# A change to a kernel

A Trainium2 kernel in raw Bass. Each change is traced through the code before it is run; then its result is given, and at the end why.

## The inputs

The reference program's inputs, by name, type and shape:

~~~text
L0_attn_h: float32 [2, 2048, 256]
L0_attn_gamma: float32 [256]
L0_attn_beta: float32 [256]
L0_attn_Wq: float32 [256, 1024]
L0_attn_bq: float32 [1024]
L0_attn_Wk: float32 [256, 1024]
L0_attn_bk: float32 [1024]
L0_attn_Wv: float32 [256, 1024]
L0_attn_bv: float32 [1024]
L0_attn_Wo: float32 [1024, 256]
L0_attn_bo: float32 [256]
L0_ffn_w_gate: int32 [768, 256]
L0_ffn_w_up: int32 [768, 256]
L0_ffn_w_down: int32 [256, 768]
~~~

## The kernel

This version passes the check below. Parts that the changes do not touch are left out, as marked.

~~~python
from contextlib import ExitStack
import concourse.bass as bass
from concourse import mybir
ALU = mybir.AluOpType
ACT = mybir.ActivationFunctionType
AX = mybir.AxisListType
F32 = mybir.dt.float32
F32R = mybir.dt.float32r
BF16 = mybir.dt.bfloat16
I32 = mybir.dt.int32
P = 128
BATCH, SEQ, DM = 2, 2048, 256
HEADS, DK = 16, 64
HALF = DK // 2
HID = 768
PAIRS = HEADS // 2
TT = SEQ // P
KC = DM // P
MC = HID // P
QK = 2 * P
TG = 4
GROUPS = TT // TG
NB = 512
BLOCKS = SEQ // NB
OC = HEADS * DK // P
SCALE = DK ** -0.5
DEQ = 1.0 / 127.0
EPS = 1e-5
MASKED = -1e30
UNITS = [(b, j, max(0, j - 4 * b) * P) for b in range(BLOCKS) for j in range(4 * b + 4)]
NU = len(UNITS)
MUNITS = [(t, c, min(NB, (t + 1) * P - c * NB)) for t in range(TT) for c in range(t // 4 + 1)]
NM = len(MUNITS)
GU = 2
NG = NU // GU
AHEAD = 18
SLOTS = 5
CHUNKS = BATCH * GROUPS
HALF_TILES = TG // 2
# ... lines 40 to 52 left out
V_PIECES = {it: {} for it in range(2 * PAIRS)}
for it in range(4):
    V_PIECES[it] = {(g, 0): (TT + 4 * it + i, 4 * it + i) for i, g in enumerate(V_GROUPS)}
    V_PIECES[PAIRS + it] = {(g, 0): (3 * TT + 4 * it + i, 4 * it + i) for i, g in enumerate(V_GROUPS)}
for it, places in BACK_PLACES.items():
    V_PIECES[it] = {place: (2 * TT + 8 * (it - 6) + i, 8 * (it - 6) + i) for i, place in enumerate(places)}
WV_LOAD = {(0, 2): 2, (0, 5): 3, (5, 3): 4, (5, 6): 5, (8, 2): 6, (8, 5): 7}
WV_SPLIT = {(0, 4): 2, (0, 7): 3, (5, 5): 4, (5, 8): 5, (8, 4): 6, (8, 7): 7}
def v_stored_for(it, chunk):
    return 0 if it < 4 else TT * (it // 4 - 1) + 4 * (chunk + 1)
EVICTED = {(g + 1) % NG: blk for g, blk in SUMMED.items()}
M_COUNT = [1 if g in (1, 5, 11, 19) else 3 if g in (3, 8, 13, 15) else 2 for g in range(NG)]
PROLOGUE_MAXIMA = 12
FIRST_COUNT = [2, 2, 2, 3, 3, 2, 2, 3, 3, 3, 3]
BLOCK_ENDS = [(units_to(b + 1) - 1) // GU for b in range(BLOCKS)]
# ... lines 68 to 74 stand in the diff
    with ExitStack() as ctx:
        def sb(name, shape, dt):
            return ctx.enter_context(nc.sbuf_tensor(name, shape, dt))
        def sem(name):
            return ctx.enter_context(nc.semaphore(name))
        with nc.sbuf_tensor("o_first_hi", [P, OC * NB], F32R) as o_first_hi:
            pass
        cos_sb = sb("cos_sb", [P, SEQ], F32)
        sin_sb = sb("sin_sb", [P, SEQ], F32)
        id_f = sb("id_f", [P, P], F32)
        mask_b = sb("mask_b", [P, 4, P], BF16)
        id_b = sb("id_b", [P, DK], BF16)
        ones_r = sb("ones_r", [P, P], F32R)
        ones_f = sb("ones_f", [P, DK], F32)
        gam = sb("gam", [P, KC], F32)
        bet = sb("bet", [P, KC], F32)
        bo_sb = sb("bo_sb", [P, DM], F32)
        w_raw = sb("w_raw", [P, KC, 2, P], F32)
        b_qk = sb("b_qk", [P, 2, 2], F32)
        b_v = sb("b_v", [P, OC], F32)
        mc = sb("mc", [P, BLOCKS, TG, 2], F32)
        mpart = sb("mpart", [P, 2, 2, BLOCKS], F32)
        r_i = sb("r_i", [P, NB // 32], F32)
        stats = sb("stats", [P, BATCH * TT, 6], F32)
        mv = sb("mv", [P, BATCH * TT, 2], F32)
        std = sb("std", [P, BATCH * TT], F32)
        next_mean = sb("next_mean", [P, TT], F32)
        rstd = sb("rstd", [P, BATCH * TT], F32)
        ln_stat = sb("ln_stat", [P, TG, 6], F32)
        ln_mv = sb("ln_mv", [P, TG, 2], F32)
        ln_dev = sb("ln_dev", [P, TG], F32)
        ln_inv = sb("ln_inv", [P, TG], F32)
        pause = sb("pause", [P, 1], F32)
        pause_act = sb("pause_act", [P, 1], F32)
        with ExitStack() as ctx_attn:
            def sba(name, shape, dt):
                return ctx_attn.enter_context(nc.sbuf_tensor(name, shape, dt))
# ... lines 112 to 137 left out
        def split_sb(name, n):
            t = sb(name, [P, 2, n], F32R)
            return [t[:, 0, :], t[:, 1, :]]
        wo_raw = sb("wo_raw", [P, OC * DM], F32)
        silu_g = [wo_raw[:, 512 * i:512 * (i + 1)] for i in range(2)]
        hid_f = [wo_raw[:, 512 * i:512 * (i + 1)] for i in range(2, 4)]
        wo_raw = wo_raw[:, :]
        wo_hl = split_sb("wo_hl", OC * DM)
        with nc.sbuf_tensor("o_first_lo", [P, OC * NB], F32R) as o_first_lo:
            pass
        o_first = [o_first_hi[:, :], o_first_lo[:, :]]
        wg_raw = sb("wg_raw", [P, KC * HID], I32)[:, :]
        wu_raw = sb("wu_raw", [P, KC * HID], I32)[:, :]
        wd_raw = sb("wd_raw", [P, MC * DM], I32)[:, :]
        wg_hl = split_sb("wg_hl", KC * HID)
# ... lines 153 to 163 stand in the diff
        with ExitStack() as ctx_ps:
            s_ps = ctx_ps.enter_context(nc.psum_tensor("s_ps", [P, 4, NB], F32))
            m_ps = ctx_ps.enter_context(nc.psum_tensor("m_ps", [P, 2, NB], F32))
            o_ps = ctx_ps.enter_context(nc.psum_tensor("o_ps", [P, NB], F32))
            x_ps = ctx_ps.enter_context(nc.psum_tensor("x_ps", [P, NB], F32))
        qk_bank = [[m_ps[:, 0, :], m_ps[:, 1, :]], [s_ps[:, 0, :], s_ps[:, 1, :]], [x_ps[:, :], x_ps[:, :]]]
        v_bank = [x_ps[:, :], s_ps[:, 2, :]]
        a_bank = [s_ps[:, 3, :], o_ps[:, :]]
        gu_ps = ctx.enter_context(nc.psum_tensor("gu_ps", [P, 4, 512], F32))
        y_ps = ctx.enter_context(nc.psum_tensor("y_ps", [P, TG * DM], F32))[:, :]
        z_ps = ctx.enter_context(nc.psum_tensor("z_ps", [P, TG * DM], F32))[:, :]
# ... lines 175 to 178 left out
        h_in = [sem(f"h_in{g}") for g in range(CHUNKS)]
# ... lines 180 to 214 left out
        maxed = sem("maxed")
# ... lines 216 to 218 left out
        scored = sem("scored")
# ... lines 220 to 228 left out
        o_stored = sem("o_stored")
# ... lines 230 to 234 left out
        z_added = sem("z_added")
# ... lines 236 to 239 left out
        c_lo = sem("c_lo")
        y_done = sem("y_done")
# ... lines 242 to 255 left out
        hid_lo = sem("hid_lo")
        z_done = sem("z_done")
        tile_done = sem("tile_done")
        out_stored = sem("out_stored")
        FIRST, MIDDLE, SWITCH, LAST = "first", "middle", "switch", "last"
        def each_pair(engine, pair):
            kinds = {0: FIRST, PAIRS - 1: SWITCH, 2 * PAIRS - 1: LAST}
            for it in range(2 * PAIRS):
                pair(kinds.get(it, MIDDLE), it, it % 2, it % PAIRS, it // PAIRS)
        FINAL = 2 * PAIRS - 1
        def group_units(g):
            return range(GU * g, GU * g + GU)
        def group_maxima(kind, g):
            ns = range(AHEAD + sum(M_COUNT[:g]), AHEAD + sum(M_COUNT[:g + 1]))
            if kind is FIRST and ns[-1] < NM:
                return range(PROLOGUE_MAXIMA + sum(FIRST_COUNT[:g]), PROLOGUE_MAXIMA + sum(FIRST_COUNT[:g + 1]))
            return ns if kind is not LAST or ns[-1] < NM else []
        block = ctx.enter_context(nc.Block())
        @block.sync
        def _(sp):
            def load_input(batch, g):
                r0 = batch * SEQ + g * TG * P
                sp.dma_start(h_all[batch][:, TG * g:TG * (g + 1), :],
                             h[r0:r0 + TG * P, :].rearrange("(t p) d -> p t d", p=P))\
# ... lines 280 to 289 left out
            def load_v(it, c0, c1, done):
                here, cols = slice(TG * c0, TG * c1), slice(it % 4 * P, (it % 4 + 1) * P)
                sp.dma_start(v[it % 2][:, here, :], v_far[it // 4, here, :, cols].rearrange("t p n -> p t n"))\
# ... lines 293 to 298 left out
            def load_ffn(dst, src, k, done):
                sp.dma_start(dst.rearrange("p (k n) -> p k n", k=k),
                             src.rearrange("(k p) n -> p k n", p=P)).then_inc(done, 16)
# ... lines 302 to 304 left out
            def load_h(rows):
                sp.dma_start(h_g.rearrange("p (t d) -> p t d", t=TG),
                             h[bass.ds(rows, TG * P), :].rearrange("(t p) d -> p t d", p=P)).then_inc(hg_in, 16)
            def store_out(rows):
                sp.dma_start(out[bass.ds(rows, TG * P), :].rearrange("(t p) d -> p t d", p=P),
                             out_g.rearrange("p (t d) -> p t d", t=TG)).then_inc(out_stored, 16)
# ... lines 311 to 316 left out
            def store_attn(it, head_rows, batch, blk):
# ... lines 318 to 320 left out
                sp.dma_start(attn[bass.ds(head_rows, P), n0:n0 + NB], o_sum[:, :]).then_inc(o_stored, 16)
            def pair(kind, it, par, pr, batch):
                rows = (pr * P)
                for g in range(NG):
                    if (it, g) in HN_LOAD:
                        c = HN_LOAD[it, g]
                        here = slice(NB * c, NB * (c + 1))
# ... lines 328 to 330 left out
                        sp.dma_start(hn_back[:, :, here], hn_far[:, :, here]).then_inc(hn_in[c], 16)
                    if g == 2 and kind is not LAST:
# ... lines 333 to 337 left out
                    if g in PIECE and kind is not LAST:
# ... lines 339 to 351 left out
                    if g == 1 and kind is not FIRST:
                        turn = isinstance(pr, int) and pr == 0
                        store_attn(it - 1, (PAIRS - 1) * P if turn else (pr * P - P), batch - turn, BLOCKS - 1)
                    if g == 1 and kind is not LAST:
                        sp.wait_ge(pv_done, max(it * NG, 1))
                        if kind is not SWITCH:
                            if v_stored_for(it + 1, 2) > 0:
                                sp.wait_ge(v_stored, 16 * v_stored_for(it + 1, 2))
                            load_v(it + 1, 0, 3, v_in)
                    if g == 1 and kind is LAST:
                        sp.wait_ge(pv_done, it * NG)
                        sp.wait_ge(qk_lo, it * (2 * BLOCKS) + 2 * BLOCKS)
                        load_ffn(wo_raw, wo, OC, wo_in)
                        load_ffn(wg_raw, wgate_t, KC, cw_in)
                        load_ffn(wu_raw, wup_t, KC, cw_in)
# ... lines 367 to 372 stand in the diff
                        sp.wait_ge(c_lo, OC)
                        load_o(NB)
            load_input(0, 0)
            for dst, src in ((id_f[:, :], ident), (gam[:, :], gamma), (bet[:, :], beta)):
                sp.dma_start(dst, src).then_inc(ln_in, 16)
            load_w(0)
            load_input(0, 1)
            load_wv(0, wv_raw[:, :])
            load_wv(1, v_part[:, :])
# ... lines 382 to 384 left out
            for dst, src in ((sin_sb[:, :], sin), (cos_sb[:, :], cos),
# ... lines 386 to 388 left out
                sp.dma_start(dst, src).then_inc(const_in, 16)
# ... lines 390 to 398 left out
                    sp.wait_ge(v_done, t + 1)
                    sp.dma_start(v_far[0, t, :, :], v_parts[t % 4]).then_inc(v_put[t % 4], 16)
                if c == 1:
                    load_b(1, 1)
            for done in v_put:
                sp.wait_ge(done, 16 * BLOCKS)
            load_v(0, 0, 3, v_in)
            for c in range(BLOCKS):
                here = slice(NB * c, NB * (c + 1))
# ... lines 408 to 415 stand in the diff
            sp.wait_ge(c_lo, 2 * OC)
            load_o(2 * NB)
            sp.wait_ge(x_added, 2)
            load_h(2 * NB)
            for c in range(CHUNKS):
                if c + 3 < CHUNKS:
                    sp.wait_ge(c_lo, (c + 3) * OC)
                    load_o((c + 3) * NB)
                if c > 0:
                    sp.wait_ge(tile_done, c + 1)
                    store_out((c - 1) * NB)
                if c + 3 < CHUNKS:
                    sp.wait_ge(x_added, c + 3)
                    load_h((c + 3) * NB)
            for t in range(0, TG, HALF_TILES):
                sp.wait_ge(tile_done, CHUNKS + 1 + t // HALF_TILES)
                r0 = (CHUNKS - 1) * NB + t * P
                sp.dma_start(out[r0:r0 + HALF_TILES * P, :].rearrange("(t p) d -> p t d", p=P),
                             out_g[:, t * DM:(t + HALF_TILES) * DM].rearrange("p (t d) -> p t d", t=HALF_TILES))\
                  .then_inc(out_stored, 16)
            sp.wait_ge(w_in, 32 * (BATCH * PAIRS + 1))
            sp.wait_ge(b_in, 16 * (BATCH * PAIRS + 1))
            sp.wait_ge(out_stored, 16 * (CHUNKS + 1) + 16)
        @block.gpsimd
        def _(pool):
            pool.wait_ge(primed, 1)
            def rest_wv(n, raw):
                pool.wait_ge(wv_hi, n + 1)
                nc.gpsimd.tensor_tensor(wv_hl[:, 1, n, :], raw, wv_hl[:, 0, n, :].bitcast(F32),
                                        ALU.subtract).then_inc(wv_lo, 1)
            def rest(i):
                g, k = i // KC, i % KC
# ... lines 448 to 451 left out
            def remainders(c):
                here = slice(NB * c, NB * (c + 1))
                for a in range(2):
                    pool.wait_ge(qk_hi, 2 * c + a + 1)
                    nc.gpsimd.tensor_tensor(qk0[:, 2 + a, here], qc[:, c % 2, a, :], qk0[:, a, here].bitcast(F32),
                                            ALU.subtract).then_inc(qk_lo, 1)
            def pair(kind, it, par, pr, batch):
                for u in range(NU):
# ... lines 460 to 462 left out
                    pool.wait_ge(exped, it * NU + (u + 1))
                    if j <= 1 and (kind is not FIRST or blk >= 2):
                        pool.wait_ge(r_done, it * BLOCKS + (blk - 1))
                    for a in range(2):
                        sums = acc[:, blk % 2, a, q0:NB]
                        probs = pt[:, u % SLOTS, a, q0:NB]
                        if j == 0:
                            last = nc.gpsimd.tensor_tensor(acc[:, 0, a, 0:P], probs[:, 0:P],
                                                           ones_f[:, 0:1].broadcast_to([P, P]), ALU.mult)
                            if a == 1:
                                last.then_inc(summed, 1)
                        elif j == 1:
                            last = nc.gpsimd.tensor_tensor(sums, pt[:, (u - 1) % SLOTS, a, q0:NB], probs, ALU.add)
                            if a == 1:
                                last.then_inc(summed, 4 if blk > 0 else 3)
                        else:
                            pool.wait_ge(summed, it * (2 * NU) + (2 * u + a - 1))
# ... lines 480 to 490 left out
        def _(act):
# ... lines 492 to 496 left out
            def weights(n, first=False):
                act.wait_ge(w_in, n * 32 + 32)
                if not first:
# ... lines 500 to 509 left out
            def evict_o(n, blk):
                act.wait_ge(pv_done, n * NG + (BLOCK_ENDS[blk] + 1))
                act.wait_ge(o_stored, (n * BLOCKS + blk) * 16 + 16)
                nc.scalar.activation(o_sum[:, :], o_ps[:, :], ACT.Copy).then_inc(o_out, 1)
            def exp_unit(kind, it, u):
                blk, j, q0 = UNITS[u]
                if kind is not FIRST or u >= SLOTS:
                    act.wait_ge(pv_done, it * NG + ((u - SLOTS) // GU + 1))
                    act.wait_ge(summed, it * (2 * NU) + 2 * (u - SLOTS + 1))
                if kind is FIRST and u == 0:
                    act.wait_ge(a_turned, 2 * TURNS)
                act.wait_ge(scored, it * NU + (u + 1))
# ... lines 522 to 543 left out
            def attn_hi(c, k, dst=o_t):
                act.wait_ge(o_in, c * 16 + 16)
                if dst is o_t:
                    act.wait_ge(y_done, c)
                nc.scalar.activation(dst[0][:, 512 * k:512 * (k + 1)], o_raw[:, k, :], ACT.Identity, bias=b_v[:, k:k + 1])\
                  .then_inc(c_hi, 1)
            def split_ffn(n):
# ... lines 551 to 554 left out
                dst, raw = ((wo_hl, wo_raw), (wg_hl, wg_raw), (wu_hl, wu_raw), (wd_hl, wd_raw))[n]
                nc.scalar.activation(dst[0], raw, ACT.Copy).then_inc(cw_hi, 1)
            def pair(kind, it, par, pr, batch):
                for g in range(NG):
                    if g in EVICTED and (g != 1 or kind is not FIRST):
                        evict_o(it - 1 if g == 1 else it, EVICTED[g])
                    if g == 5 and kind is FIRST:
                        act.wait_ge(hn_stored, 16 * BLOCKS)
                    if g - 2 in PIECE and kind is not LAST:
# ... lines 564 to 567 left out
                    if g == 0 and kind is not LAST:
                        weights(it + 1)
                    if g in TURN_M and (g != NG - 1 or kind is not LAST):
# ... lines 571 to 577 left out
                    if g in FFN_SPLIT and kind is LAST:
                        split_ffn(FFN_SPLIT[g])
                    if g in OUT_SPLIT and kind is LAST:
                        for k in OUT_SPLIT[g]:
                            act.wait_ge(cw_lo, 4)
                            attn_hi(0, k, o_first)
# ... lines 584 to 614 left out
            weights(0, first=True)
# ... lines 616 to 634 left out
            next_rows(1)
            evict_v_first(3)
            rounded(2)
            shifts(0, 0)
            next_rows(2)
            next_rows(3)
            next_affine(0)
            next_affine(1)
            rounded(3)
# ... lines 644 to 650 stand in the diff
            def x1_in(c, keep, kept_before=True):
                for k in range(KC):
                    act.wait_ge(x_turned, c * KC + (k + 1))
                    nc.scalar.activation(x1_t[0][:, 512 * k:512 * (k + 1)], gu_bank[2 + k], ACT.Copy).then_inc(x_hi, 1)
                if kept_before:
                    act.wait_ge(z_added, c)
                nc.scalar.activation(x1_keep[keep], x1_g, ACT.Copy).then_inc(x_kept, 1)
            def hidden(c, ahead):
                if ahead is not None:
                    for k in range(EARLY):
                        attn_hi(ahead, k)
                for m in range(MC + 1):
                    if m < MC:
                        act.wait_ge(gate_up, c * MC + (m + 1))
                        if m >= 2:
                            act.wait_ge(hid_done, c * MC + (m - 1))
                        nc.scalar.activation(silu_g[m % 2], gu_bank[2 - 2 * (m % 2)], ACT.Silu, scale=DEQ)\
                          .then_inc(silu_done, 1)
                    if m >= 1:
                        act.wait_ge(hid_done, c * MC + m)
                        nc.scalar.activation(hid_t[0][:, 512 * (m - 1):512 * m], hid_f[(m - 1) % 2], ACT.Copy)\
                          .then_inc(hid_hi, 1)
                    if ahead is not None and EARLY + m < OC:
                        attn_hi(ahead, EARLY + m)
            def cycle(c, par, ahead=None):
                hidden(c, ahead)
                x1_in(c + 1, 1 - par)
                root(c * 2 + 1)
# ... lines 679 to 688 stand in the diff
                attn_hi(2, k)
            x1_in(1, 1, False)
            root(2)
            with act.Fori(0, (CHUNKS - 4) // 2) as two:
                cycle(two * 2 + 1, 1, two * 2 + 3)
                cycle(two * 2 + 2, 0, two * 2 + 4)
            cycle(CHUNKS - 3, 1, CHUNKS - 1)
            cycle(CHUNKS - 2, 0)
            hidden(CHUNKS - 1, None)
            for n in range(2 * CHUNKS - 2, 2 * CHUNKS + 1):
                root(n)
        @block.vector
        def _(dve):
            nc.vector.memset(ones_f[:, :], 1.0).then_inc(o_stored, 16)
            nc.vector.memset(ones_r[:, :].bitcast(F32), 1.0 / DK).then_inc(out_stored, 16)
            nc.vector.memset(mc[:, :, :, :], 0.0).then_inc(normed, 1)
            nc.vector.memset(r_i[:, :], 0.0).then_inc(tile_done, 1)
            nc.vector.memset(pause[:, :], 0.0).then_inc(z_added, 1)
# ... lines 707 to 738 left out
            def maximum(n, m):
                t, c, w = MUNITS[m]
                dve.wait_ge(m_scored, n * NM + (m + 1))
                parts = t // TG + 1
                dst = mc[:, t // TG, t % TG, :] if parts == 1 else mpart[:, t % 2, :, c]
                nc.vector.tensor_reduce(dst, m_ps[:, :, 0:w], AX.X, ALU.max, negate=True).then_inc(maxed, 1)
                if parts > 1 and c == parts - 1:
                    dve.wait_ge(maxed, n * NM + (m + 1))
# ... lines 747 to 767 left out
            def piece_lo(n, c, a, par):
                here = slice(NB * c, NB * (c + 1))
# ... lines 770 to 772 left out
                nc.vector.tensor_tensor(qk[par][:, 2 + a, here], qc[:, c % 2, a, :], qk[par][:, a, here].bitcast(F32),
# ... lines 774 to 788 left out
            def attn_lo(c, k, dst=o_t):
                here = slice(512 * k, 512 * (k + 1))
                dve.wait_ge(c_hi, c * OC + (k + 1))
                nc.vector.scalar_tensor_tensor(dst[1][:, here], o_raw[:, k, :], b_v[:, k:k + 1],
                                               dst[0][:, here].bitcast(F32), ALU.add, ALU.subtract)\
                  .then_inc(c_lo, 1)
            def split_ffn(n):
                dst, raw = ((wo_hl, wo_raw), (wg_hl, wg_raw), (wu_hl, wu_raw), (wd_hl, wd_raw))[n]
                dve.wait_ge(cw_hi, n + 1)
                nc.vector.tensor_tensor(dst[1], raw, dst[0].bitcast(F32), ALU.subtract).then_inc(cw_lo, 1)
            def pair(kind, it, par, pr, batch):
                for g in range(NG):
# ... lines 801 to 803 left out
                    if g - 1 in PIECE and kind is not LAST:
                        products(it + 1, *PIECE[g - 1], 1 - par, 2)
                    ms = group_maxima(kind, g)
                    for m in ms[:2]:
                        maximum(it, m) if m < NM else maximum(it + 1, m - NM)
                    if g - 2 in PIECE and kind is not LAST:
                        piece_lo(it + 1, *PIECE[g - 2], 1 - par)
                    if g == 1 and kind is not LAST:
# ... lines 812 to 820 left out
                    if g - 1 in PIECE and kind is not LAST:
                        turned_sum(it + 1, *PIECE[g - 1])
                    for m in ms[2:]:
                        maximum(it, m) if m < NM else maximum(it + 1, m - NM)
                    if g in FFN_SPLIT and kind is LAST:
                        split_ffn(FFN_SPLIT[g])
                    if g in OUT_SPLIT and kind is LAST:
                        for k in OUT_SPLIT[g]:
                            attn_lo(0, k, o_first)
            def next_lo(c, k):
                here = slice(NB * c, NB * (c + 1))
                dve.wait_ge(a_hi, TURNS + KC * c + (k + 1))
                nc.vector.tensor_tensor(hn[:, 1, k, here], hn_back[:, k, here], hn[:, 0, k, here].bitcast(F32),
# ... lines 834 to 877 left out
            def norm(x, n, rows_done, before=None, tiles=range(TG)):
                before, count = n * (2 * TG + 1) if before is None else before, len(tiles)
                for t in tiles:
                    nc.vector.bn_stats(ln_stat[:, t, :], x[:, t * DM:(t + 1) * DM]).then_inc(ln_stats, 1)
                dve.wait_ge(ln_stats, before + count)
                nc.vector.memset(pause[:, :], 0.0).then_inc(ln_stats, 1)
                for t in tiles:
# ... lines 885 to 890 left out
                for t in tiles:
                    nc.vector.tensor_scalar(x[:, t * DM:(t + 1) * DM], x[:, t * DM:(t + 1) * DM],
                                            ln_mv[:, t, 0:1], ln_inv[:, t:t + 1],
                                            ALU.subtract, ALU.mult).then_inc(rows_done, 1)
            def add_residual(c, first=False):
                dve.wait_ge(hg_in, c * 16 + 16)
                dve.wait_ge(y_done, c + 1)
                if not first:
                    dve.wait_ge(x_kept, c)
                    dve.wait_ge(x_turned, c * KC)
                nc.vector.scalar_tensor_tensor(x1_g, h_g, 2.0, y_ps, ALU.mult, ALU.add).then_inc(x_added, 1)
            def first_norm(c, n):
                dve.wait_ge(x_added, c + 1)
                x3 = x1_g.rearrange("p (t d) -> p t d", t=TG)
                nc.vector.tensor_tensor(x3, x3, bo_sb[:, :].unsqueeze(1).broadcast_to([P, TG, DM]),
                                        ALU.add).then_inc(x_biased, 1)
                dve.wait_ge(x_biased, c + 1)
                norm(x1_g, n, ln_rows)
            def x1_lo(c):
                for k in range(KC):
                    dve.wait_ge(x_hi, c * KC + (k + 1))
# ... lines 912 to 918 stand in the diff
                for m in range(MC + 1):
                    if m < MC:
                        dve.wait_ge(silu_done, c * MC + (m + 1))
                        if m >= 2:
                            dve.wait_ge(hid_hi, c * MC + (m - 1))
# ... lines 924 to 929 stand in the diff
                                                hid_t[0][:, 512 * (m - 1):512 * m].bitcast(F32), ALU.subtract)\
                          .then_inc(hid_lo, 1)
                    if ahead is not None and EARLY + m < OC:
                        attn_lo(ahead, EARLY + m)
            def second_norm(c, par, n):
                dve.wait_ge(z_done, c + 1)
                dve.wait_ge(x_kept, c + 1)
                dve.wait_ge(out_stored, c * 16 + 16)
                nc.vector.scalar_tensor_tensor(out_g, z_ps, DEQ, x1_keep[par], ALU.mult, ALU.add).then_inc(z_added, 1)
                dve.wait_ge(z_added, c + 2)
                norm(out_g, n, out_rows)
                dve.wait_ge(out_rows, c * TG + TG)
                nc.vector.memset(pause[:, :], 0.0).then_inc(tile_done, 1)
            def last_norm(half):
                c, before = CHUNKS - 1, (2 * CHUNKS - 1) * (2 * TG + 1)
                tiles = range(HALF_TILES * half, HALF_TILES * (half + 1))
                here = slice(tiles[0] * DM, (tiles[-1] + 1) * DM)
                dve.wait_ge(z_done, c + 1 + half)
                if half == 0:
                    dve.wait_ge(x_kept, c + 1)
                    dve.wait_ge(out_stored, c * 16 + 16)
                nc.vector.scalar_tensor_tensor(out_g[:, here], z_ps[:, here], DEQ, x1_keep[c % 2][:, here],
                                               ALU.mult, ALU.add).then_inc(z_added, 1)
                dve.wait_ge(z_added, c + 2 + half)
                norm(out_g, 2 * CHUNKS - 1 + half, out_rows, before + half * (2 * HALF_TILES + 1), tiles)
                dve.wait_ge(out_rows, c * TG + HALF_TILES * (half + 1))
                nc.vector.memset(pause[:, :], 0.0).then_inc(tile_done, 1)
            def cycle(c, par, ahead=None):
                hidden(c, ahead)
                x1_lo(c + 1)
                second_norm(c - 1, 1 - par, c * 2 + 1)
                if ahead is not None:
                    add_residual(c + 2)
# ... lines 963 to 973 stand in the diff
                attn_lo(2, k)
            x1_lo(1)
            add_residual(2)
            first_norm(2, 2)
            with dve.Fori(0, (CHUNKS - 4) // 2) as two:
                cycle(two * 2 + 1, 1, two * 2 + 3)
                cycle(two * 2 + 2, 0, two * 2 + 4)
            cycle(CHUNKS - 3, 1, CHUNKS - 1)
            cycle(CHUNKS - 2, 0)
            hidden(CHUNKS - 1, None)
            second_norm(CHUNKS - 2, 0, 2 * CHUNKS - 2)
# ... lines 985 to 987 left out
        def _(pe):
            def product(dst, lhs, rhs, first=True, last=True):
                nc.tensor.matmul(dst, lhs[0], rhs[0], start=first, stop=False)
                nc.tensor.matmul(dst, lhs[1], rhs[0], start=False, stop=False)
                return nc.tensor.matmul(dst, lhs[0], rhs[1], start=False, stop=last)
            halves = (slice(0, DK), slice(DK, P))
            def turn_input(i):
# ... lines 995 to 999 left out
                for j in range(TG):
                    last = nc.tensor.transpose(a_bank[i % 2][:, j * P:(j + 1) * P],
                                               h_all[batch][:, TG * g + j, k * P:(k + 1) * P], id_f[:, :])
                last.then_inc(a_turned, 1)
            def project(n, c, a, i):
                here = slice(NB * c, NB * (c + 1))
                if c == 0 and a == 0:
                    pe.wait_ge(w_lo, n + 1)
                for k in range(KC):
                    last = product(qk_bank[i][a], [w_hl[:, x, k, a * P:(a + 1) * P] for x in range(2)],
                                   [hn[:, x, k, here] for x in range(2)], first=(k == 0), last=(k == KC - 1))
                last.then_inc(qk_proj, 1)
            def project_v(n, t, bank):
                pe.wait_ge(wv_lo, KC * (n // TT + 1))
                here = slice(P * t, P * (t + 1))
                for k in range(KC):
                    last = product(bank, [hn[:, x, k, here] for x in range(2)], [wv_hl[:, x, k, :] for x in range(2)],
                                   first=(k == 0), last=(k == KC - 1))
                last.then_inc(v_proj, 1)
            def maxima(n, par, m):
# ... lines 1020 to 1023 left out
                q, k = slice(t * P, (t + 1) * P), slice(NB * c, NB * c + w)
                for a, rows in enumerate(halves):
                    last = nc.tensor.matmul(m_ps[:, a, 0:w], qk[par][rows, 0, q], qk[par][rows, 1, k],
                                            start=True, stop=not diag)
                if diag:
                    for x in range(2):
                        for a, rows in enumerate(halves):
                            last = nc.tensor.matmul(m_ps[:, a, w - P + DK * x:w - P + DK * (x + 1)],
                                                    mask_b[rows, 2 + x, :], id_b[rows, :], start=False, stop=x == 1)
                last.then_inc(m_scored, 1)
            def scores(kind, it, par, u):
                blk, j, q0 = UNITS[u]
                if kind is not FIRST or u >= 2:
                    pe.wait_ge(exped, it * NU + (u - 1))
# ... lines 1038 to 1040 left out
                q, k = slice(NB * blk + q0, NB * (blk + 1)), slice(j * P, (j + 1) * P)
# ... lines 1042 to 1050 left out
                for a, rows in enumerate(halves):
                    last = nc.tensor.matmul(dst[a], ones_r[rows, :], aux[rows, q0:NB], start=False, stop=not diag)
                if diag:
                    for x in range(2):
                        for a, rows in enumerate(halves):
                            last = nc.tensor.matmul(s_ps[:, two + a, q0 + DK * x:q0 + DK * (x + 1)],
                                                    mask_b[rows, x, :], id_b[rows, :], start=False, stop=x == 1)
                last.then_inc(scored, 1)
            def turn_maxima(n, blk):
                if blk == 0:
                    pe.wait_ge(maxed, n * NM + TG)
                else:
                    pe.wait_ge(m_rows, n * (TT - TG) + TG * blk)
                for t in range(TG):
                    for a, rows in enumerate(halves):
                        last = nc.tensor.matmul(x_ps[rows, t * P:(t + 1) * P], mc[:, blk, t, a:a + 1].broadcast_to([P, DK]),
                                                id_f[:, :], start=True, stop=True, skip_group_check=True)
                last.then_inc(m_turned, 1)
            def weigh(kind, it, par, g):
                for u in group_units(g):
                    blk, j, q0 = UNITS[u]
                    n = 4 * blk + 4
                    pe.wait_ge(exped, it * NU + (u + 1))
# ... lines 1074 to 1080 left out
                    for a, rows in enumerate(halves):
                        last = nc.tensor.matmul(o_ps[rows, q0:NB], v[par][:, j, rows], pt[:, u % SLOTS, a, q0:NB],
                                                start=(j == 0), stop=(j == n - 1), skip_group_check=True)
                last.then_inc(pv_done, 1)
            def sums(it, blk):
                pe.wait_ge(summed, it * (2 * NU) + 2 * units_to(blk + 1))
                for a, rows in enumerate(halves):
                    last = nc.tensor.matmul(x_ps[rows, :], ones_f[:, :], acc[:, blk % 2, a, :], start=True, stop=True)
                last.then_inc(r_done, 1)
            def pair(kind, it, par, pr, batch):
                nxt = kind is not LAST
                def shared_free(g, behind):
                    for place in range(2 * (NG * it + g) + behind - 1, -1, -1):
# ... lines 1094 to 1100 left out
                        if not late and b in PIECE and n < FINAL:
# ... lines 1102 to 1104 left out
                        if not late and b in TURN_M and (b < NG - 1 or n < FINAL):
# ... lines 1106 to 1115 left out
                for g in range(NG):
                    ms = group_maxima(kind, g)
                    us = group_units(g)
                    def some_maxima(which):
                        for m in which:
                            pe.wait_ge(maxed, it * NM + m)
                            maxima(it, par, m) if m < NM else maxima(it + 1, 1 - par, m - NM)
                    some_maxima(ms[:1])
                    scores(kind, it, par, us[0])
                    scores(kind, it, par, us[1])
                    some_maxima(ms[1:2])
                    if g in TURN_M and (g != NG - 1 or nxt):
                        shared_free(g, 0)
                        turn_maxima(it + 1 if g == NG - 1 else it, TURN_M[g])
                    if g in PIECE and kind is SWITCH:
                        pe.wait_ge(a_lo, TURNS + KC * (PIECE[g][0] + 1))
                    if g in PIECE and nxt:
                        shared_free(g, 0)
# ... lines 1134 to 1139 stand in the diff
                        weigh(kind, it - 1, 1 - par, NG - 1)
                    if g in SUMMED and (g > 0 or kind is not FIRST):
# ... lines 1142 to 1147 stand in the diff
                    pe.wait_ge(cos_done, 2 * (c - 1))
                for a in range(2):
                    project(0, c, a, c % 2)
            def project_v_first(t):
                if t >= 2:
                    pe.wait_ge(v_done, t - 1)
                project_v(t, t, v_bank[t % 2])
            def turn_chunk(c):
                for i in range(KC * c, KC * (c + 1)):
                    turn_input(i)
            def first_maximum(m):
                if m > 0:
                    pe.wait_ge(maxed, m)
# ... lines 1161 to 1174 left out
            for m in range(TG):
                first_maximum(m)
                project_v_first(3 * TG + m)
            pe.wait_ge(v_done, TT - 1)
            turn_maxima(0, 0)
            for m in range(TG, PROLOGUE_MAXIMA):
                first_maximum(m)
                turn_input(TURNS + m - TG)
            pe.wait_ge(a_affine, 2 * TURNS)
# ... lines 1184 to 1196 stand in the diff
                    for t in range(TG):
                        last = nc.tensor.transpose(gu_bank[2 + k][:, t * P:(t + 1) * P],
                                                   x1_g[:, t * DM + k * P:t * DM + (k + 1) * P], id_f[:, :])
                    last.then_inc(x_turned, 1)
            def ffn_up(c, first=False):
                pe.wait_ge(x_lo, c * KC + KC)
                for m in range(MC):
                    if not first or m >= 2:
                        pe.wait_ge(hid_done, c * MC + (m - 1))
                    for dst, w in ((gu_bank[2 - 2 * (m % 2)], wg_hl), (gu_bank[3 - 2 * (m % 2)], wu_hl)):
                        for k in range(KC):
                            last = product(dst, [x[:, k * HID + m * P:k * HID + (m + 1) * P] for x in w],
# ... lines 1209 to 1223 stand in the diff
                turn_x1(c + 1)
            def next_out(c):
                pe.wait_ge(c_lo, c * OC + 3 * OC)
                pe.wait_ge(x_added, c + 2)
                project_out(c + 2)
            def cycle(c, ahead):
                ffn_up(c)
# ... lines 1231 to 1244 stand in the diff
            project_out(1)
            ffn_down(0)
            next_turn(0)
            next_out(0)
            with pe.Fori(0, CHUNKS - 3) as c:
# ... lines 1250 to 1256 stand in the diff
           L0_attn_Wv, L0_attn_bv, L0_attn_Wo, L0_attn_bo, L0_ffn_w_gate, L0_ffn_w_up, L0_ffn_w_down):
    import ml_dtypes
    import numpy as np
    import concourse.bacc as bacc
    from concourse.bass_utils import run_bass_kernel_spmd
    theta = np.float32(1.0) / np.float32(10000.0) ** (np.arange(0, DK, 2, dtype=np.float32) / np.float32(DK))
    angle = np.arange(SEQ, dtype=np.float32)[:, None] * theta[None, :].astype(np.float32)
    rows = np.concatenate([angle.T] * 4)
    sign = np.where(np.arange(P)[:, None] % DK < HALF, np.float32(1), np.float32(-1))
# ... lines 1266 to 1271 left out
    bqk = with_first(np.stack([L0_attn_bq, L0_attn_bk]), P).reshape(2, PAIRS + 1, P).transpose(1, 2, 0)
    arrays = {
        "h": L0_attn_h, "gamma": np.reshape(L0_attn_gamma, (KC, P)).T, "beta": np.reshape(L0_attn_beta, (KC, P)).T,
        "wqkv": with_first(np.stack([L0_attn_Wq, L0_attn_Wk, L0_attn_Wv]), P),
        "bqk": bqk, "bv": np.reshape(L0_attn_bv, (OC, P)).T,
# ... lines 1277 to 1288 left out
    out = nc.dram_tensor("out", (BATCH, SEQ, DM), F32, kind="ExternalOutput").ap()
    v_far = nc.dram_tensor("v_far", (2 * PAIRS // 4, TT, P, NB), F32, kind="Internal").ap()
# ... lines 1291 to 1293 left out
~~~

## The check

Each version is built for the chip and then run in the instruction-level simulator with its race detector on. The run must end, and the outputs must be finite and agree with the reference within bounds. A version can fail by a data race, a semaphore race, a deadlock, NaN or inf, wrong values, a read of memory that it has not written, or a refusal by the build. The simulator fills memory that was never written with NaN and refuses most reads of bytes that still belong to an earlier tile.

## Change 1, to the kernel above

~~~diff
--- before.py
+++ after.py
@@ -68,7 +68,8 @@
 HN_SPLIT = {(6, 7): 0, (6, 11): 1, (6, 16): 2, (7, 1): 3}
 HN_LOAD = {(6, 5): 0, (6, 9): 1, (6, 14): 2, (6, 18): 3}
 FFN_SPLIT = {5: 0, 7: 1, 9: 2, 11: 3}
-OUT_SPLIT = {g: range(g - 12, g - 11) for g in range(12, 20)}
+OUT_SPLIT = {g: range(2 * g - 24, 2 * g - 22) for g in range(12, 16)}
+OUT_GROUP = 17
 def postln_block_kernel(nc, h, gamma, beta, wqkv, bqk, bv, wo, bo, wgate_t, wup_t, wdown_t,
                         cos, sin, ident, masks, attn, hn_far, v_far, out):
     h, out = h.rearrange("b s d -> (b s) d"), out.rearrange("b s d -> (b s) d")
@@ -153,11 +154,11 @@
         wu_hl = split_sb("wu_hl", KC * HID)
         wd_hl = split_sb("wd_hl", MC * DM)
         o_raw = sb("o_raw", [P, OC, 512], F32)
+        h_g = sb("h_g", [P, TG * DM], F32)[:, :]
+        x1_g = sb("x1_g", [P, TG * DM], F32)[:, :]
+        o_t = split_sb("o_t", OC * 512)
         x1_keep1 = sb("x1_keep1", [P, TG * DM], F32)[:, :]
         out_g = sb("out_g", [P, TG * DM], F32)[:, :]
-        o_t = split_sb("o_t", OC * 512)
-        h_g = sb("h_g", [P, TG * DM], F32)[:, :]
-        x1_g = sb("x1_g", [P, TG * DM], F32)[:, :]
         x1_t = split_sb("x1_t", KC * 512)
         x1_keep = [sb("x1_keep0", [P, TG * DM], F32)[:, :], x1_keep1]
         hid_t = split_sb("hid_t", MC * 512)
@@ -367,6 +368,7 @@
                         load_ffn(wd_raw, wdown_t, MC, cw_in)
                         sp.wait_ge(o_stored, 16 * BLOCKS * PAIRS + 16)
                         load_o(0)
+                        load_h(0)
                     if g in EVICTED and g != 1:
                         store_attn(it, rows, batch, EVICTED[g])
                     if g == NG - 1 and kind is LAST:
@@ -408,8 +410,6 @@
                 sp.wait_ge(a_affine, TURNS + KC * (c + 1))
                 sp.dma_start(hn_far[:, :, here], hn_next[:, :, here]).then_inc(hn_stored, 16)
             each_pair(sp, pair)
-            sp.wait_ge(scored, 2 * PAIRS * NU)
-            load_h(0)
             store_attn(FINAL, (PAIRS - 1) * P, 1, BLOCKS - 1)
             sp.wait_ge(x_added, 1)
             load_h(NB)
@@ -644,7 +644,6 @@
             for i in range(2, TURNS):
                 next_affine(i)
             each_pair(act, pair)
-            evict_o(FINAL, BLOCKS - 1)
             def root(n):
                 act.wait_ge(ln_eps, n + 1)
                 nc.scalar.activation(ln_dev[:, :], ln_mv[:, :, 1], ACT.Sqrt).then_inc(ln_std, 1)
@@ -679,10 +678,10 @@
                 if ahead is not None:
                     root(c * 2 + 2)
             root(0)
+            evict_o(FINAL, BLOCKS - 1)
             x1_in(0, 0, False)
             act.wait_ge(pv_done, 2 * PAIRS * NG)
             act.wait_ge(r_done, 2 * PAIRS * BLOCKS)
-            act.wait_ge(o_stored, 16 * BLOCKS * 2 * PAIRS + 16)
             hidden(0, 1)
             root(1)
             for k in range(OC):
@@ -912,7 +911,7 @@
                     nc.vector.tensor_tensor(x1_t[1][:, 512 * k:512 * (k + 1)], gu_bank[2 + k],
                                             x1_t[0][:, 512 * k:512 * (k + 1)].bitcast(F32), ALU.subtract)\
                       .then_inc(x_lo, 1)
-            def hidden(c, ahead):
+            def hidden(c, ahead, first=False):
                 if ahead is not None:
                     for k in range(EARLY):
                         attn_lo(ahead, k)
@@ -924,6 +923,8 @@
                             dve.wait_ge(hid_lo, c * MC + (m - 1))
                         nc.vector.scalar_tensor_tensor(hid_f[m % 2], gu_bank[3 - 2 * (m % 2)], DEQ,
                                                        silu_g[m % 2], ALU.mult, ALU.mult).then_inc(hid_done, 1)
+                    if first and m == MC - 2:
+                        dve.wait_ge(o_stored, 16 * BLOCKS * 2 * PAIRS + 16)
                     if m >= 1:
                         dve.wait_ge(hid_hi, c * MC + m)
                         nc.vector.tensor_tensor(hid_t[1][:, 512 * (m - 1):512 * m], hid_f[(m - 1) % 2],
@@ -963,11 +964,11 @@
                     first_norm(c + 2, c * 2 + 2)
             add_residual(0, True)
             first_norm(0, 0)
+            x1_lo(0)
             turn_sums(FINAL, BLOCKS - 1)
             invert(FINAL, BLOCKS - 1)
             divide(FINAL, BLOCKS - 1)
-            x1_lo(0)
-            hidden(0, 1)
+            hidden(0, 1, True)
             add_residual(1)
             first_norm(1, 1)
             for k in range(OC):
@@ -1134,6 +1135,10 @@
                         project(it + 1, *PIECE[g], 2)
                     values_piece(g, 0)
                     some_maxima(ms[2:])
+                    if g == OUT_GROUP and kind is LAST:
+                        pe.wait_ge(maxed, 2 * PAIRS * NM)
+                        pe.wait_ge(c_lo, OC)
+                        project_out(0, o_first)
                     if g > 0:
                         weigh(kind, it, par, g - 1)
                     elif kind is not FIRST:
@@ -1142,6 +1147,13 @@
                         shared_free(g, 1)
                         sums(it - 1 if g == 0 else it, SUMMED[g])
                     values_piece(g, 1)
+            def project_out(c, src=o_t):
+                for t in range(TG):
+                    for k in range(OC):
+                        last = product(y_ps[:, t * DM:(t + 1) * DM],
+                                       [x[:, 512 * k + t * P:512 * k + (t + 1) * P] for x in src],
+                                       [x[:, k * DM:(k + 1) * DM] for x in wo_hl], first=(k == 0), last=(k == OC - 1))
+                last.then_inc(y_done, 1)
             def project_qk(c):
                 pe.wait_ge(a_lo, 2 * (c + 1))
                 if c >= 2:
@@ -1184,13 +1196,6 @@
             pe.wait_ge(cos_done, 8)
             pe.wait_ge(v_done, TT)
             each_pair(pe, pair)
-            def project_out(c, src=o_t):
-                for t in range(TG):
-                    for k in range(OC):
-                        last = product(y_ps[:, t * DM:(t + 1) * DM],
-                                       [x[:, 512 * k + t * P:512 * k + (t + 1) * P] for x in src],
-                                       [x[:, k * DM:(k + 1) * DM] for x in wo_hl], first=(k == 0), last=(k == OC - 1))
-                last.then_inc(y_done, 1)
             def turn_x1(c):
                 pe.wait_ge(ln_rows, c * TG + TG)
                 for k in range(KC):
@@ -1209,15 +1214,27 @@
                                            [x[:, 512 * k:512 * (k + 1)] for x in x1_t],
                                            first=(k == 0), last=(k == KC - 1))
                     last.then_inc(gate_up, 1)
-            def ffn_down(c, halves_done=False):
+            def down_product(t, m):
+                return product(z_ps[:, t * DM:(t + 1) * DM],
+                               [x[:, 512 * m + t * P:512 * m + (t + 1) * P] for x in hid_t],
+                               [x[:, m * DM:(m + 1) * DM] for x in wd_hl], first=(m == 0), last=(m == MC - 1))
+            def ffn_down(c):
                 pe.wait_ge(hid_lo, c * MC + MC)
                 pe.wait_ge(z_added, c + 1)
                 for t in range(TG):
                     for m in range(MC):
-                        last = product(z_ps[:, t * DM:(t + 1) * DM],
-                                       [x[:, 512 * m + t * P:512 * m + (t + 1) * P] for x in hid_t],
-                                       [x[:, m * DM:(m + 1) * DM] for x in wd_hl], first=(m == 0), last=(m == MC - 1))
-                    if t == TG - 1 or halves_done and t == HALF_TILES - 1:
+                        last = down_product(t, m)
+                last.then_inc(z_done, 1)
+            def ffn_down_early(c, halves_done=False):
+                pe.wait_ge(z_added, c + 1)
+                for m in range(MC):
+                    pe.wait_ge(hid_lo, c * MC + m + 1)
+                    for t in range(0, TG, HALF_TILES):
+                        last = down_product(t, m)
+                for t in range(1, TG, HALF_TILES):
+                    for m in range(MC):
+                        last = down_product(t, m)
+                    if t == TG - 1 or halves_done:
                         last.then_inc(z_done, 1)
             def next_turn(c):
                 pe.wait_ge(hid_done, c * MC + (MC - 1))
@@ -1231,14 +1248,13 @@
                 next_turn(c)
                 if ahead:
                     next_out(c)
-                ffn_down(c)
-            pe.wait_ge(maxed, 2 * PAIRS * NM)
-            pe.wait_ge(c_lo, OC)
-            project_out(0, o_first)
+                    ffn_down(c)
+                else:
+                    ffn_down_early(c)
             weigh(LAST, FINAL, 1, NG - 1)
+            turn_x1(0)
             pe.wait_ge(r_turned, FINAL * BLOCKS + 3)
             sums(FINAL, BLOCKS - 1)
-            turn_x1(0)
             ffn_up(0, True)
             pe.wait_ge(c_lo, 2 * OC)
             pe.wait_ge(x_added, 1)
@@ -1250,7 +1266,7 @@
                 cycle(c + 1, True)
             cycle(CHUNKS - 2, False)
             ffn_up(CHUNKS - 1)
-            ffn_down(CHUNKS - 1, True)
+            ffn_down_early(CHUNKS - 1, True)
 _INS = ["h", "gamma", "beta", "wqkv", "bqk", "bv", "wo", "bo", "wgate_t", "wup_t", "wdown_t",
         "cos", "sin", "ident", "masks"]
 def kernel(L0_attn_h, L0_attn_gamma, L0_attn_beta, L0_attn_Wq, L0_attn_bq, L0_attn_Wk, L0_attn_bk,
~~~

### Trace

1. Hunks in order.
 - `OUT_SPLIT` becomes two k per group over g 12..15, and `OUT_GROUP = 17` is new.
 - SBUF order: `h_g`, `x1_g` trade places with `x1_keep1`, `out_g` around `o_t`.
 - SP: `load_h(0)` moves into the LAST pair at g == 1, and its `scored` wait goes.
 - ACT: `evict_o(FINAL, 3)` moves after `root(0)`, and the full `o_stored` wait goes.
 - DVE: `hidden` gains `first` with an `o_stored` wait at m == MC-2, and `x1_lo(0)` moves ahead of `turn_sums`, `invert`, `divide`.
 - PE: `project_out(0, o_first)` moves into g 17 of LAST; `turn_x1(0)` goes before `sums`; `ffn_down` splits into a plain and an early form on `z_ps`, `hid_lo`, `z_done`.

2. Split indices. `range(2*g-24, 2*g-22)` gives 0,1 at g 12 and 6,7 at g 15. That is all of OC = 1024/128 = 8, in order, so `c_hi` and `c_lo` still end at 8. `FFN_SPLIT` ends at g 11; ACT waits `cw_lo, 4` before each `attn_hi`. `o_first_lo` (16 KiB) covers `wg_raw`, `wu_raw` and 4 KiB of `wd_raw`. DVE writes it after `c_hi`, which ACT raised after `cw_lo` 4, so all raw reads are over. Closed.

3. PSUM under `project_out` at g 17. The ctx_ps tensors take 4+2+1+1 banks and are then freed; `gu_ps` takes 4 banks, `y_ps` 2 (4 KiB), `z_ps` 2. If allocation follows that order, `y_ps` is `m_ps`. Are maxima still running there? NM = 4(1+2+3+4) = 40 and AHEAD = 18. M_COUNT sums over g 0..10 are 2,3,5,8,10,11,13,15,18,20,22, so LAST group 10 does maxima 38 and 39. Group 11 begins at 40 and returns an empty list. PE waits `maxed, 2 * PAIRS * NM` = 640, and each maximum adds one. PIECE work is skipped in LAST and uses `x_ps`. The banks are free.

4. Does `c_lo` 8 at PE g 17 deadlock? DVE supplies it at g 15. ACT reaches g 15 after exponentials up to about u = 31, which need `pv_done` of (31-5)//2+1 = 14 groups, or weigh(13), issued by PE at g 14. Even one group ahead, u = 33 needs 15 groups, issued at g 15. Scores for those units precede g 17 as well. The input `load_o(0)` is issued at SP g 1 after batch 0 is stored. No cycle appears. `project_out` is defined in the PE body before `each_pair(pe, pair)` runs, so the name resolves.

5. `wo_hl` operands: both halves are written before `cw_lo` 4, which precedes `c_hi` and so `c_lo`. `y_done` becomes 1 at g 17; `add_residual(0, True)` waits for `y_done` 1 and `hg_in` 16. `load_h(0)` is still the first `hg_in` increment; `load_h(NB)` still waits `x_added, 1`.

6. SBUF places, in KiB from `wo_raw`: `wo_raw` 0-8, `wo_hl` to 24, raws to 42, splits to 78, `o_raw` to 94. Then old `x1_keep1` 94-98, `out_g` 98-102, `o_t` 102-134, `h_g` 134-138, `x1_g` 138-142. New: `h_g` 94-98, `x1_g` 98-102, `o_t` unmoved, `x1_keep1` 134-138, `out_g` 138-142. The total is unchanged, so there is no space question.

7. Is 94-98 dead at LAST g 1? SP has waited `pv_done` it*NG and all `qk_lo`, so v[0] and the projection buffers are finished there; a `v[0]` of 16×128 fp32 would be 8 KiB. The attention buffers' order stands in lines 112-137, left out, so this stays open. In the other direction, `x1_keep1` and `out_g` at 134-142 are written after `hidden(0, 1)`, behind full `pv_done` and `r_done`, so that half closes.

8. Final tail order. PE: weigh(19), turn_x1(0), sums, ffn_up. DVE: add_residual, first_norm, x1_lo(0), turn_sums, invert, divide, hidden. ACT: root(0), evict_o, x1_in(0), waits, hidden. `turn_x1` needs `ln_rows` 4 from `first_norm`, which needs root(0), now ahead of `evict_o`: fine. `evict_o` needs `pv_done` 320 (weigh(19) precedes) and `o_stored` 63·16+16 = 1024, from SP's earlier stores. `x1_lo` needs `x_hi`, after `evict_o`. `sums` needs `r_turned` 63, from the pair. No cycle.

9. `turn_x1(0)` writes `gu_bank[2]`, `[3]`, the former score banks. weigh(19) waits `exped` 640 on PE, and only the exponentials are seen reading scores. Closed.

10. `x_turned` no longer implies `sums` done. `x1_in(0)` and `x1_lo(0)` write `x1_t` (142-150) and `x1_keep0` (150-154). Could `acc` or `pt` lie there while Pool finishes the last units? ACT's full `pv_done` and `r_done` waits come after `x1_in(0)` and before `hidden`, so `o_t` and `hid_t` (154-178) are covered, but 142-154 is not. The placement is unprinted. This is the main residual risk of a race.

11. Removed ACT `o_stored` wait. DVE now waits 16·4·16+16 = 1040: one memset of 16 plus 64 stores. SP's last store follows `each_pair` directly and needs only `divide`, which DVE issues before `hidden`. At m = 4 the next write is `hid_t[1]` block 3, at 166+6 = 172 KiB. The wait guards `o_sum` if it lies at 172 or higher; the place is unprinted, but the precise m suggests it was measured. Chunk 4's `load_o` waits `c_lo` 32, reached by attn_lo(3) after that DVE wait, so batch 1 rows are stored before they are read.

12. `ffn_down_early`: `z_ps` tiles t 0,1 share one bank, t 2,3 the other. The m loop interleaves t 0 and 2 only, in different banks. Then t 1 starts in the bank of the finished t 0, and t 3 in that of the finished t 2. The Trainium skill's PSUM page says a first flag clears bits over the whole bank, not data, so complete sums survive. `hid_lo` is waited at c·6+m+1, reaching c·6+6. With `halves_done`, `z_done` rises at t = 1 and t = 3, and t = 0 came earlier; matmuls complete in program order per the skill's TensorE page. `last_norm(0)` then reads the first bank while PE writes only the second. Without the flag there is one increment, at t = 3.

13. Early `z_added`: c+1 needs `second_norm(c-1)`. For c = CHUNKS-2 it follows `x1_lo(c+1)`, whose `next_turn` PE has already issued. For the last chunk it follows `hidden`, fed by `ffn_up`. No deadlock. Last, `evict_o` reads `o_ps`, which `z_ps` reuses: `ffn_down(0)` waits all `hid_lo`, issued after `divide`. Closed.

14. No printed line breaks. Semaphore totals, banks and order hold; the swap leaves `o_t` unmoved, and the relocated wait matches a specific block. The riskiest access is the early `x1_t` write in step 10, followed by the early `h_g` load; for both the buffer order is unprinted. For the new `y_ps` write, the 640 `maxed` wait closes it. The forecast is a pass, with a data race as the alternative.

Verdict before the run: it passes the check (chance of passing: 71 in 100).

### Result

The version passed the check. It also gave the right result on a Trainium2 chip.

## Why change 1 passed

A near version failed with a data race:

~~~text
PsumBankConflict: PSUM bank conflict (core 0): DVE READ(z_ps) and the earlier PE WRITE(z_ps) both use PSUM bank 6, partitions 0-31, and nothing orders them: the earlier instruction is PE instruction #13550 and engine DVE is only synchronized with PE instructions through #13532.
Prior Instruction I-27963 :  PE Matmult out=[dt.float32@z_ps_set+256:[[1024, 128], [1, 256]]] in=[dt.float32r@wd_hl_set+2816:[[3072, 128], [1, 256]], dt.float32r@hid_t_set+2688:[[6144, 128], [1, 128]]] start_tensor_calc=False stop_tensor_calc=True tile_size=(128, 128) tile_position=(0, 0) 
[cut]
~~~

From that version to this one (the hunks that bear on the fault; one other is left out):

~~~diff
--- before.py
+++ after.py
@@ -942,12 +944,11 @@
             def last_norm(half):
                 c, before = CHUNKS - 1, (2 * CHUNKS - 1) * (2 * TG + 1)
-                tiles = range(half, TG, HALF_TILES)
-                def these(x):
-                    return x.rearrange("p (t d) -> p t d", t=TG)[:, half::HALF_TILES, :]
+                tiles = range(HALF_TILES * half, HALF_TILES * (half + 1))
+                here = slice(tiles[0] * DM, (tiles[-1] + 1) * DM)
                 dve.wait_ge(z_done, c + 1 + half)
                 if half == 0:
                     dve.wait_ge(x_kept, c + 1)
                     dve.wait_ge(out_stored, c * 16 + 16)
-                nc.vector.scalar_tensor_tensor(these(out_g), these(z_ps), DEQ, these(x1_keep[c % 2]),
+                nc.vector.scalar_tensor_tensor(out_g[:, here], z_ps[:, here], DEQ, x1_keep[c % 2][:, here],
                                                ALU.mult, ALU.add).then_inc(z_added, 1)
                 dve.wait_ge(z_added, c + 2 + half)
@@ -1231,10 +1232,9 @@
                     for t in range(0, TG, HALF_TILES):
                         last = down_product(t, m)
-                if halves_done:
-                    last.then_inc(z_done, 1)
                 for t in range(1, TG, HALF_TILES):
                     for m in range(MC):
                         last = down_product(t, m)
-                last.then_inc(z_done, 1)
+                    if t == TG - 1 or halves_done:
+                        last.then_inc(z_done, 1)
             def next_turn(c):
                 pe.wait_ge(hid_done, c * MC + (MC - 1))
~~~

The likeliest break is the last chunk's handover from PE to DVE. `ffn_down_early` works out tiles 0 and 2, then 1 and 3. A tile is `DM` = 256 fp32 columns, so tiles 0 and 1 fill one 2 KiB bank and tiles 2 and 3 the next. `if t == TG - 1 or halves_done` raises `z_done` after tile 1 and again after tile 3. `last_norm(0)` waits for 8 and reads `z_ps[:, here]`, tiles 0 and 1, while PE has only tile 3 left, in the other bank.

The near version raised `z_done` before the tile 1 loop, and DVE read `half::HALF_TILES`, tiles 0 and 2. Its message shows this: the write `z_ps_set+256` is tile 1, bank 6. DVE is synchronized through #13532, and #13550 is 18 matmuls later, which is tile 1's six products of three, so #13532 ends the tiles 0 and 2 phase. The DVE read is therefore likely `last_norm(0)`.

The rule, from the message and the Trainium skill's PSUM page: two engines' accesses to one bank and quadrant must be ordered even at different columns.

The early `project_out` holds by `pe.wait_ge(maxed, 2 * PAIRS * NM)` and `pe.wait_ge(c_lo, OC)`.

The trace in hindsight. The forecast was right. Step 12 decided it: it placed `z_done` at tiles 1 and 3 and had PE writing only the second bank during the first read, the very point where the near version failed. Recounted: 40 maxima per pair, in LAST 22 of them in groups 0 to 10 after the first 18; 640, 1024 and 1040; `hid_t[1]` block 3 at 172 KiB.

Steps 7, 10 and 11 rested on left-out buffer placements, and step 4 partly on an estimate of where ACT stands. The pass settles for the simulator the doubts over the early `h_g` load, the early `x1_t` and `x1_keep0` writes and the moved `o_stored` wait; the printed lines alone do not.

To carry over. When a PSUM result is handed over in parts while the producer goes on writing, group the parts by bank: check that each signal comes after the last write to every bank its reader touches, not only after the columns read.
